# Routed-block gathers: twenty staging slots laid partly under w1_sb, clamped gather indices, and a fully unrolled expert pipeline

A Trainium2 kernel in raw Bass, reviewed for correctness before it was run.

## The reference

~~~python
import numpy as np
import jax
import jax.numpy as jnp
def _softmax(x, axis=-1):
    return jax.nn.softmax(x, axis=axis)
def _gelu(x):
    return jax.nn.gelu(x, approximate=True)
def _silu(x):
    return jax.nn.silu(x)
def _sigmoid(x):
    return jax.nn.sigmoid(x)
def _layernorm(x, axis=-1, eps=1e-05):
    m = jnp.mean(x, axis=axis, keepdims=True)
    v = jnp.var(x, axis=axis, keepdims=True)
    return (x - m) / jnp.sqrt(v + eps)
def _scatter_add(tgt, idx, src, axis=0):
    return tgt.at[idx].add(src)
def _segment_sum(src, seg, n):
    return jax.ops.segment_sum(src, seg, n)
kernel_name = 'mk_lm_tower_d1_tok_ids512_r4_99c064'
def setup_inputs(seed: int=0):
    np.random.seed(seed)
    _w = jnp.asarray
    def _rec_inputs():
        import jax
        import jax.numpy as jnp
        _rk = jax.random.key(seed)
        x = jax.random.randint(jax.random.fold_in(_rk, 1), (4, 512), 0, 12564, jnp.int32)
        return x
    x = _rec_inputs()
    def _L0_tok_setup():
        import jax, jax.numpy as jnp
        import numpy as np
        VOCAB = 50257
        PROJ_DIM = 128
        B, S = (8, 1024)
        key = jax.random.key(seed)
        kx, kw = jax.random.split(key)
        x = jax.random.randint(kx, (B, S), 0, VOCAB)
        W = jax.random.normal(kw, (PROJ_DIM, VOCAB), dtype=jnp.float32) * 0.02
        return {'x': x, 'W': W}
    _L0_tok_all = _L0_tok_setup()
    _L0_tok_in = {k: v for k, v in _L0_tok_all.items() if k in ('W',)}
    del _L0_tok_all
    def _L0_attn_setup():
        import jax, jax.numpy as jnp
        import numpy as np
        BATCH, SEQ, DIN, H, DOUT = (8, 512, 128, 128, 128)
        def _ssm(x, A, B, C):
            xb = jnp.einsum('btd,hd->bth', x, B)
            s0 = jnp.zeros((x.shape[0], A.shape[0]), dtype=x.dtype)
            def step(s, xb_t):
                s = jnp.tanh(s @ A.T + xb_t)
                return (s, s)
            _, states = jax.lax.scan(step, s0, jnp.swapaxes(xb, 0, 1))
            states = jnp.swapaxes(states, 0, 1)
            return jnp.einsum('bth,oh->bto', states, C)
        key = jax.random.key(seed)
        ks = jax.random.split(key, 8)
        s = 1.0 / np.sqrt(H)
        return {'x': jax.random.normal(ks[0], (BATCH, SEQ, DIN), dtype=jnp.float32), 'A': jax.random.normal(ks[1], (H, H), dtype=jnp.float32) * s, 'B': jax.random.normal(ks[2], (H, DIN), dtype=jnp.float32) * s, 'C': jax.random.normal(ks[3], (H, H), dtype=jnp.float32) * s, 'Wg': jax.random.normal(ks[4], (H, H), dtype=jnp.float32) * s, 'bg': jnp.zeros((H,), dtype=jnp.float32), 'Wo': jax.random.normal(ks[5], (DOUT, H), dtype=jnp.float32) * s, 'bo': jnp.zeros((DOUT,), dtype=jnp.float32)}
    _L0_attn_all = _L0_attn_setup()
    _L0_attn_in = {k: v for k, v in _L0_attn_all.items() if k in ('A', 'B', 'C', 'Wg', 'bg', 'Wo', 'bo')}
    del _L0_attn_all
    def _L0_ffn_setup():
        import jax, jax.numpy as jnp
        import numpy as np
        E = 8
        K = 1
        D = 128
        I = 512
        B, T = (2, 512)
        key = jax.random.key(seed)
        ks = jax.random.split(key, 7)
        s = 0.02
        x = jax.random.normal(ks[0], (B, T, D), jnp.float32)
        gate_w = jax.random.normal(ks[1], (E, D), jnp.float32) * s
        w1 = jax.random.normal(ks[2], (E, I, D), jnp.float32) * s
        w2 = jax.random.normal(ks[3], (E, D, I), jnp.float32) * s
        w3 = jax.random.normal(ks[4], (E, I, D), jnp.float32) * s
        sw1 = jax.random.normal(ks[5], (I, D), jnp.float32) * s
        sw2 = jax.random.normal(ks[6], (D, I), jnp.float32) * s
        return {'x': x, 'gate_w': gate_w, 'w1': w1, 'w2': w2, 'w3': w3, 'sw1': sw1, 'sw2': sw2}
    _L0_ffn_all = _L0_ffn_setup()
    _L0_ffn_in = {k: v for k, v in _L0_ffn_all.items() if k in ('gate_w', 'w1', 'w2', 'w3', 'sw1', 'sw2')}
    del _L0_ffn_all
    return {'x': x, 'L0_tok_W': _L0_tok_in['W'], 'L0_attn_A': _L0_attn_in['A'], 'L0_attn_B': _L0_attn_in['B'], 'L0_attn_C': _L0_attn_in['C'], 'L0_attn_Wg': _L0_attn_in['Wg'], 'L0_attn_bg': _L0_attn_in['bg'], 'L0_attn_Wo': _L0_attn_in['Wo'], 'L0_attn_bo': _L0_attn_in['bo'], 'L0_ffn_gate_w': _L0_ffn_in['gate_w'], 'L0_ffn_w1': _L0_ffn_in['w1'], 'L0_ffn_w2': _L0_ffn_in['w2'], 'L0_ffn_w3': _L0_ffn_in['w3'], 'L0_ffn_sw1': _L0_ffn_in['sw1'], 'L0_ffn_sw2': _L0_ffn_in['sw2']}
def reference(x, L0_tok_W, L0_attn_A, L0_attn_B, L0_attn_C, L0_attn_Wg, L0_attn_bg, L0_attn_Wo, L0_attn_bo, L0_ffn_gate_w, L0_ffn_w1, L0_ffn_w2, L0_ffn_w3, L0_ffn_sw1, L0_ffn_sw2):
    import jax
    import jax.numpy as jnp
    def _L0_tok_ref(x, W):
        import jax, jax.numpy as jnp
        import numpy as np
        VOCAB = 50257
        PROJ_DIM = 128
        B, S = (8, 1024)
        return jnp.take(W.T, x, axis=0)
    def _L0_attn_ref(x, A, B, C, Wg, bg, Wo, bo):
        import jax, jax.numpy as jnp
        import numpy as np
        BATCH, SEQ, DIN, H, DOUT = (8, 512, 128, 128, 128)
        def _ssm(x, A, B, C):
            xb = jnp.einsum('btd,hd->bth', x, B)
            s0 = jnp.zeros((x.shape[0], A.shape[0]), dtype=x.dtype)
            def step(s, xb_t):
                s = jnp.tanh(s @ A.T + xb_t)
                return (s, s)
            _, states = jax.lax.scan(step, s0, jnp.swapaxes(xb, 0, 1))
            states = jnp.swapaxes(states, 0, 1)
            return jnp.einsum('bth,oh->bto', states, C)
        h = _ssm(x, A, B, C)
        gated = jax.nn.sigmoid(jnp.einsum('bth,gh->btg', h, Wg) + bg) * h
        return jnp.einsum('bth,oh->bto', gated, Wo) + bo
    def _L0_ffn_ref(x, gate_w, w1, w2, w3, sw1, sw2):
        import jax, jax.numpy as jnp
        import numpy as np
        E = 8
        K = 1
        D = 128
        I = 512
        B, T = (2, 512)
        xf = x.reshape(-1, D)
        logits = xf @ gate_w.T
        wts, idx = jax.lax.top_k(logits, K)
        wts = jax.nn.softmax(wts, axis=-1)
        comb = jnp.einsum('nke,nk->ne', jax.nn.one_hot(idx, E, dtype=xf.dtype), wts)
        h = jax.nn.silu(jnp.einsum('nd,eid->nei', xf, w1)) * jnp.einsum('nd,eid->nei', xf, w3)
        y = jnp.einsum('nei,edi->nd', h * comb[:, :, None], w2)
        y = y + jax.nn.gelu(xf @ sw1.T, approximate=False) @ sw2.T
        return y.reshape(x.shape)
    h = _L0_tok_ref(x, L0_tok_W)
    h = h + _L0_attn_ref(_layernorm(h, axis=-1), L0_attn_A, L0_attn_B, L0_attn_C, L0_attn_Wg, L0_attn_bg, L0_attn_Wo, L0_attn_bo)
    h = h + _L0_ffn_ref(_layernorm(h, axis=-1), L0_ffn_gate_w, L0_ffn_w1, L0_ffn_w2, L0_ffn_w3, L0_ffn_sw1, L0_ffn_sw2)
    return h
_drawn_inputs = setup_inputs
def setup_inputs(seed=0):
    import zlib
    import numpy as np
    out = dict(_drawn_inputs(seed))
    spreads = {'L0_attn_bg': (0.0, 0.1), 'L0_attn_bo': (0.0, 0.1)}
    factors = {}
    for name, (base, spread) in spreads.items():
        noise = np.random.default_rng([zlib.crc32(name.encode()), seed]).standard_normal(out[name].shape)
        drawn = base * np.exp(spread * noise) if base else spread * noise
        out[name] = jnp.asarray(drawn.astype(out[name].dtype))
    for name, factor in factors.items():
        out[name] = (out[name] * factor).astype(out[name].dtype)
    return out
~~~

## The kernel before

This version passed the check below.

Parts that the change does not touch are left out, as marked.

~~~python
from contextlib import ExitStack
import numpy as np
import concourse.bass as bass
from concourse import mybir
P = 128
BATCH, SEQ = 4, 512
EXPERTS, INNER = 8, 512
CHUNK = 16
CHUNKS = SEQ // CHUNK
WARM = 40
MEET = 5
COLS = CHUNKS * BATCH
PADK = -(-WARM // CHUNK)
XB = PADK + CHUNKS
XW = BATCH * XB
STEPS = WARM + CHUNK
MAIN = (1 + WARM) * COLS
ROWS = BATCH * SEQ
TILES = ROWS // P
GROUPS = TILES // 4
GC = 4 * P
PPP = 2
PAIRS = TILES // 2
PC = 2 * P
MAX_STEP = 32
HIGH_STEP = MAX_STEP + 6
FIRST_TILE = -WARM % CHUNK
IC = INNER // P
PARTS = 8
UPS = 4
WEIGHTS = 6
BLOCKS = TILES + EXPERTS - 1
RING = 4
INVERT_AT = 0
FEW = BLOCKS // RING * RING
X_SCALE = 2.0 ** 8
EPS = 1e-5
TOL = 2.0 ** -18
F32 = mybir.dt.float32
I32 = mybir.dt.int32
F16 = mybir.dt.float16
ALU = mybir.AluOpType
ACT = mybir.ActivationFunctionType
AX = mybir.AxisListType
C_IDENT, C_RANK, C_ONES, C_REV, C_CARRY, C_BLOCK, C_POW = 0, 128, 256, 384, 512, 640, 824
C_END = 840
C_LANE, C_NTH, C_ROW, C_SPARE, C_LATE = 0, 128, 151, 167, 190
def shape_constants():
    c = np.zeros((P, C_END), np.float32)
# ... lines 50 to 53 left out
    c[:, C_REV:C_REV + P] = np.tile(EXPERTS - np.arange(EXPERTS), TILES)
    c[:, C_CARRY:C_CARRY + P] = np.tile(np.arange(TILES) > 0, EXPERTS)
    c[:, C_BLOCK:C_BLOCK + BLOCKS * EXPERTS] = np.repeat(np.arange(BLOCKS), EXPERTS)
    c[:, C_POW:C_POW + TILES] = -0.5
    return c
def index_constants():
    c = np.zeros((P, C_LATE), np.float32)
# ... lines 61 to 63 left out
    c[:, C_ROW:C_ROW + TILES] = q * TILES + t + 1
    c[:, C_SPARE:C_SPARE + BLOCKS] = ROWS + k * P + q + 1
    return c
def build(nc, tok, consts, places, emb, sq, bg, bo, gate, w1, w3, w2, sw1, sw2, out, x_rows):
    with ExitStack() as ctx:
        def sb(name, shape, dt=F32):
            return ctx.enter_context(nc.sbuf_tensor(name, shape, dt))
        def sem(name):
            return ctx.enter_context(nc.semaphore(name))
        bank = [ctx.enter_context(nc.psum_tensor(f"bank{i}", [P, 512], F32)) for i in range(8)]
        turned = (bank[4], bank[7])
        tok_sb = sb("tok_sb", [P, TILES], I32)
        cst = sb("cst", [P, C_END])
        late = sb("late", [P, C_LATE])
# ... lines 78 to 117 left out
        agree = sb("agree", [1, 1])
        agree_i = sb("agree_i", [1, 1], I32)
        wgc = sb("wgc", [P, P])
        gate_t = sb("gate_t", [P, 2, PC])
# ... lines 122 to 127 left out
        norm2 = sb("norm2", [P, 4, P])
        rows = sb("rows", [P, TILES, 2 * P], F16)
        x_ffn = sb("x_ffn", [P, 2, TILES * P], F16)
        ET = EXPERTS * TILES
        logits = sb("logits", [P, ET])
# ... lines 133 to 140 left out
        place_own = sb("place_own", [P, ET])
        blocks_i0 = sb("blocks_i0", [P, EXPERTS], I32)
        blocks_i = sb("blocks_i", [P, EXPERTS], I32)
        blocks_end = sb("blocks_end", [P, EXPERTS])
        blocks_start = sb("blocks_start", [P, EXPERTS])
        slot_f = sb("slot_f", [P, TILES])
        slot_i = sb("slot_i", [P, TILES], I32)
        past = sb("past", [1, BLOCKS * EXPERTS])
        block_expert_f = sb("block_expert_f", [1, BLOCKS])
        block_expert = sb("block_expert", [1, BLOCKS], I32)
        few_blocks = sb("few_blocks", [1, 1], I32)
        lane_i, nth_i = (sb(n, [P, TILES], I32) for n in ("lane_i", "nth_i"))
        nth_hot = sb("nth_hot", [P, TILES, BLOCKS], F16)
        nth_row = sb("nth_row", [P, TILES, BLOCKS], F16)
        spare = sb("spare", [P, BLOCKS])
        row_of = sb("row_of", [P, BLOCKS], I32)
        ups = (bank[0], bank[1], bank[5], bank[6])
        lane_hot = w1_sb[:, 2 * INNER:2 * INNER + TILES * P // 2].bitcast(F16).rearrange("q (t p) -> q t p", p=P)
        act_hi, act_lo = (w[:, 0:TILES * P * IC // 2].bitcast(F16).rearrange("i (g n j) -> i g n j", g=GROUPS, n=IC)
                          for w in (states, w3_sb))
        xblk = sb("xblk", [P, RING, 2 * P], F16)
        xblk_t = sb("xblk_t", [P, 2, 2 * P], F16)
        silu, prod = (w3_sb[:, i * 2 * INNER:(i + 1) * 2 * INNER].rearrange("i (u j) -> i u j", u=2) for i in range(2))
        out_part = sb("out_part", [P, 2, P])
        prod_hi, prod_lo = (w1_sb[:, i * INNER:(i + 1) * INNER].bitcast(F16).rearrange("i (u j) -> i u j", u=2)
                            for i in range(2))
        out_blk = [sb(f"out_blk{i}", [P, P]) for i in range(RING)]
        tok_in, small_in = sem("tok_in"), sem("small_in")
        w_in = [sem(f"w_in{j}") for j in range(3 * PARTS)]
        max_ready, max_turned, diag_ready, max_spread, scales_ready, ident16_ready = (
            sem(n) for n in ("max_ready", "max_turned", "diag_ready", "max_spread", "scales_ready", "ident16_ready"))
        w_high, sh_split, w_split = sem("w_high"), sem("sh_split"), sem("w_split")
        sh_weights_in = sem("sh_weights_in")
        late_in, blank = sem("late_in"), sem("blank")
        gathered = [sem(f"gathered{n}") for n in range(PAIRS)]
        dve_step = sem("dve_step")
        var_ready, rstd_ready, norm_ready = sem("var_ready"), sem("rstd_ready"), sem("norm_ready")
        norm_turned, x_ready, pads_zero = sem("norm_turned"), sem("x_ready"), sem("pads_zero")
        pre_ready, state_ready = sem("pre_ready"), sem("state_ready")
        close_ready, close_turned, agree_ready = sem("close_ready"), sem("close_turned"), sem("agree_ready")
        seq_pre, seq_state, seq_kept = sem("seq_pre"), sem("seq_state"), sem("seq_kept")
        bg_ready, resid_ready = sem("bg_ready"), sem("resid_ready")
        wgc_done, wgc_ready, c_done, wg_done, tanh_ready, gated_ready, wo_done, attn_ready = (
            sem(n) for n in ("wgc_done", "wgc_ready", "c_done", "wg_done", "tanh_ready", "gated_ready", "wo_done",
                             "attn_ready"))
        var2_ready, rstd2_ready, rows_ready, rows_turned, xffn_ready, logits_done = (
            sem(n) for n in ("var2_ready", "rstd2_ready", "rows_ready", "rows_turned", "xffn_ready", "logits_done"))
        norm2_ready, rows_high = sem("norm2_ready"), sem("rows_high")
        onehot_ready, counts_done, hots_ready, inverse_done, index_ready, experts_ready = (
            sem(n) for n in ("onehot_ready", "counts_done", "hots_ready", "inverse_done", "index_ready",
                             "experts_ready"))
        x_stored = sem("x_stored")
        up_done, gelu_done, act_high, down_done, base_ready, base_stored = (
            sem(n) for n in ("up_done", "gelu_done", "act_high", "down_done", "base_ready", "base_stored"))
        act_low = sem("act_low")
        xblk_in = [sem(f"xblk_in{i}") for i in range(RING)]
        out_stored = [sem(f"out_stored{i}") for i in range(RING)]
        blk_turned, xt_ready, h_done, silu_ready, prod_ready = (
            sem(n) for n in ("blk_turned", "xt_ready", "h_done", "silu_ready", "prod_ready"))
        prod_turned, prod_high, prod_low, y_done, part_ready, outb_ready = (
            sem(n) for n in ("prod_turned", "prod_high", "prod_low", "y_done", "part_ready", "outb_ready"))
        block = ctx.enter_context(nc.Block())
        def pipelined(eng, body, lag):
            eng.wait_ge(experts_ready, 1)
            few = eng.value_load(few_blocks[0:1, 0:1], min_val=0, max_val=1)
            lo = 2 * RING
            hi = lo + (BLOCKS - lo) // RING * RING
            assert hi == FEW
            for k in range(lo):
                body(k, k % RING, k, BLOCKS)
            with eng.Fori(0, (hi - lo) // RING) as m:
                for v in range(RING):
                    body(m * RING + (lo + v), v, None, BLOCKS)
            for is_few, end in ((0, BLOCKS), (1, FEW)):
                with eng.If(few == is_few):
                    for k in range(hi, end + lag):
                        body(k, k % RING, k, end)
        def pair_tiles(n):
            t = (FIRST_TILE + 2 * n) % TILES
            return (t, t + 1)
        def part(j):
            width = EXPERTS * INNER // PARTS
            return slice(j % PARTS * width, (j % PARTS + 1) * width)
        def ts4(n):
            return slice(n % 2 * 2, n % 2 * 2 + 2)
        def ring_count(k, v):
            return (k - v) * (16 // RING) + 16
        x_at = x_in[:].rearrange("h (p b k) -> h p b k", p=CHUNK, b=BATCH)
        by_batch = lambda ap: ap.rearrange("h (b c) -> h b c", b=BATCH)
        scale, unscale = scale_i[:].bitcast(F32), unscale_i[:].bitcast(F32)
        silu_in, prod_scale, y_unscale, gelu_in, act_scale, base_unscale = (factor[:, i:i + 1] for i in range(6))
        @block.sync
        def _(sp):
            def per_tile(rows_of, g):
                return rows_of.rearrange("(q t) d -> q t d", t=TILES)[:, 4 * g:4 * g + 4, :]
            sp.dma_start(tok_sb[:], tok).then_inc(tok_in, 16)
            sp.dma_start(cst[:], consts).then_inc(small_in, 16)
# ... lines 238 to 244 left out
            for j in range(3 * PARTS):
                if 1 + j < PAIRS:
                    sp.wait_ge(gathered[1 + j], 32)
                w_sb, w = ((w1_sb, w1), (w3_sb, w3), (w2_sb, w2))[j // PARTS]
                sp.dma_start(w_sb[:, part(j)], w[:, part(j)]).then_inc(w_in[j], 16)
            sp.dma_start(late[:], places).then_inc(late_in, 16)
            for g in range(GROUPS):
                sp.wait_ge(rows_ready, 2 * g + 2)
                sp.dma_start(per_tile(x_rows, g), rows[:, 4 * g:4 * g + 4, :]).then_inc(x_stored, 16)
            for g in range(GROUPS):
                sp.wait_ge(base_ready, g + 1)
                sp.dma_start(per_tile(out[0:ROWS, :], g), attn_out[:, 4 * g:4 * g + 4, :]).then_inc(base_stored, 16)
            sp.wait_ge(base_stored, 16 * GROUPS)
        @block.gpsimd
        def _(pool):
            pool.memset(xblk[:], 0.0).then_inc(blank, 1)
            pool.wait_ge(tok_in, 16)
            for n in range(PAIRS + 2):
                if n < PAIRS:
                    for t in pair_tiles(n):
                        pool.indirect_dma_start(out=emb_rows[:, t, :], out_offset=None, in_=emb,
                                                in_offset=bass.IndirectOffsetOnAxis(ap=tok_sb[:, t:t + 1], axis=0),
                                                ).then_inc(gathered[n], 16)
                if n >= 2:
                    t0 = pair_tiles(n - 2)[0]
                    if n == 2:
                        pool.wait_ge(small_in, 80)
                    pool.wait_ge(var_ready, n - 1)
                    pool.tensor_tensor(rstd[:, t0:t0 + 2], vareps[:, t0:t0 + 2], cst[:, C_POW:C_POW + 2], ALU.pow
                                       ).then_inc(rstd_ready, 1)
            pool.wait_ge(norm_ready, TILES)
            for g in range(GROUPS):
                ts = slice(4 * g, 4 * g + 4)
                pool.tensor_tensor(emb_rows[:, ts, :], emb_rows[:, ts, :],
                                   bo_sb[:].unsqueeze(1).to_broadcast([P, 4, P]), ALU.add).then_inc(resid_ready, 1)
            for s in range(PAIRS + 1):
                if s < PAIRS:
                    ts = slice(2 * s, 2 * s + 2)
                    pool.wait_ge(var2_ready, s + 1)
                    pool.tensor_tensor(rstd2[:, ts], vareps2[:, ts], cst[:, C_POW:C_POW + 2], ALU.pow
                                       ).then_inc(rstd2_ready, 1)
                if s >= 1:
                    n = s - 1
                    ts = slice(2 * n, 2 * n + 2)
                    pool.wait_ge(rows_high, n + 1)
                    pool.tensor_tensor(rows[:, ts, P:2 * P], norm2[:, ts4(n), :], rows[:, ts, 0:P], ALU.subtract
                                       ).then_inc(rows_ready, 1)
            pool.wait_ge(blank, 1)
            pool.wait_ge(x_stored, 16 * GROUPS)
            pool.wait_ge(index_ready, 1)
            last_row = pool.to_reg(ROWS - 1)
            def take_block(k):
                if k >= RING:
                    pool.wait_ge(blk_turned, k - RING + 1)
                pool.indirect_dma_start(out=xblk[:, k % RING, :], out_offset=None, in_=x_rows,
                                        in_offset=bass.IndirectOffsetOnAxis(ap=row_of[:, k:k + 1], axis=0),
                                        bounds_check=last_row, oob_is_err=False).then_inc(xblk_in[k % RING], 16)
            def add_block(k):
                pool.wait_ge(outb_ready, k + 1)
                pool.indirect_dma_start(out=out, out_offset=bass.IndirectOffsetOnAxis(ap=row_of[:, k:k + 1], axis=0),
                                        in_=out_blk[k % RING][:], in_offset=None, compute_op=ALU.add
                                        ).then_inc(out_stored[k % RING], 16)
            for k in range(RING):
                take_block(k)
            pool.wait_ge(experts_ready, 1)
            few = pool.value_load(few_blocks[0:1, 0:1], min_val=0, max_val=1)
            pool.wait_ge(base_stored, 16 * GROUPS)
            for k in range(FEW):
                if k + RING < BLOCKS:
                    take_block(k + RING)
                add_block(k)
            with pool.If(few == 0):
                for k in range(FEW, BLOCKS):
                    add_block(k)
                for v in range(RING):
                    pool.wait_ge(out_stored[v], 16 * len(range(v, BLOCKS, RING)))
            for v in range(RING):
                pool.wait_ge(out_stored[v], 16 * len(range(v, FEW, RING)))
                pool.wait_ge(xblk_in[v], 16 * len(range(v, BLOCKS, RING)))
        @block.tensor
        def _(pe):
            pe.wait_ge(small_in, 80)
            pe.matmul(bank[4][:, 0:P], c_nat, wgt, start=True, stop=True).then_inc(wgc_done, 1)
            def turn_pair(n):
                if n >= 2:
                    pe.wait_ge(x_ready, n - 1)
                for i in range(2):
                    pe.wait_ge(norm_ready, 2 * n + i + 1)
                    mm = pe.transpose(bank[2 + n % 2][:, i * P:(i + 1) * P], norm_rows[:, n % 2 * 2 + i, :], ident)
                mm.then_inc(norm_turned, 1)
            turn_pair(0)
            pe.wait_ge(pads_zero, 1)
            for i in range(STEPS):
                if i < CHUNK and i % PPP == 0:
# ... lines 339 to 341 left out
                pre = bank[i % 2][:, 0:COLS]
                pe.matmul(by_batch(pre), bt, x_at[:, p, :, PADK - shift:XB - shift], start=True, stop=False)
                pe.wait_ge(state_ready, i + 1)
                pe.matmul(pre, at, states[:, i * COLS:(i + 1) * COLS], start=False, stop=True).then_inc(pre_ready, 1)
                if i % PPP == 0 and i // PPP + 1 < PAIRS:
                    turn_pair(i // PPP + 1)
# ... lines 348 to 357 left out
                if i == STEPS - 2:
                    pe.wait_ge(agree_ready, 1)
                    ok = pe.value_load(agree_i[0:1, 0:1], min_val=0, max_val=1)
            with pe.If(ok == 0):
                pe.wait_ge(state_ready, 1 + STEPS)
                with pe.Fori(0, CHUNKS) as c:
                    for p in range(CHUNK):
                        pre = bank[p % 2][:, 0:BATCH]
                        pe.matmul(pre.unsqueeze(2), bt, x_at[:, p, :, bass.ds(c + PADK, 1)], start=True, stop=False)
                        pe.wait_ge(seq_state, c * CHUNK + (p + 1))
                        pe.matmul(pre, at, piece[:, (p - 1) % CHUNK, :], start=False, stop=True).then_inc(seq_pre, 1)
                pe.wait_ge(seq_kept, CHUNKS)
            pe.wait_ge(wgc_ready, 1)
# ... lines 371 to 380 left out
            def up(n):
# ... lines 382 to 384 left out
                for j, (a, b) in enumerate(halves):
                    mm = pe.matmul(ups[n % UPS][:], sw1_hl[:, a, i * P:(i + 1) * P], x_ffn[:, b, g * GC:(g + 1) * GC],
                                   start=(j == 0), stop=(j == 2))
                mm.then_inc(up_done, 1)
            gate(0)
            for s in range(PAIRS + 5):
# ... lines 391 to 397 left out
                if 0 <= s - 1 < PAIRS:
# ... lines 399 to 402 left out
                    for i in range(2):
                        mm = pe.matmul(bank[4 + n % 2][:, i * P:(i + 1) * P], gated[:, n % 2, i * P:(i + 1) * P], wot,
                                       start=True, stop=True)
                    mm.then_inc(wo_done, 1)
                if 0 <= s - 4 < PAIRS:
                    n = s - 4
# ... lines 409 to 411 left out
                    for h in range(2):
                        for i in range(2):
                            mm = pe.transpose(bank[6][:].bitcast(F16)[:, (2 * h + i) * P:(2 * h + i + 1) * P],
                                              rows[:, 2 * n + i, h * P:(h + 1) * P], ident16[:])
                    mm.then_inc(rows_turned, 1)
                if 0 <= s - 5 < PAIRS:
                    n = s - 5
                    pe.wait_ge(xffn_ready, n + 1)
                    for t in range(2 * n, 2 * n + 2):
                        for h in range(2):
                            mm = pe.matmul(bank[7][:, t * 2 * EXPERTS:(t + 1) * 2 * EXPERTS],
                                           x_ffn[:, h, t * P:(t + 1) * P], gate_hl[:].rearrange("d h e -> d (h e)"),
                                           start=(h == 0), stop=(h == 1))
                    if n == PAIRS - 1:
                        mm.then_inc(logits_done, 1)
                if PAIRS <= s < PAIRS + 2:
                    if s == PAIRS:
                        pe.wait_ge(gated_ready, PAIRS)
                    up(s - PAIRS)
            def down(m):
# ... lines 432 to 436 left out
                for i in range(IC):
                    for j, (a, b) in enumerate(halves):
                        mm = pe.matmul(bank[2 + g % 2][:, t * P:(t + 1) * P],
                                       (act_hi, act_lo)[a][:, g, i, t * P:(t + 1) * P],
                                       sw2_hl[:, b, i * P:(i + 1) * P],
                                       start=(i == 0 and j == 0), stop=(i == IC - 1 and j == 2))
                if t == 3:
                    mm.then_inc(down_done, 1)
            pe.wait_ge(attn_ready, PAIRS)
            up(2)
# ... lines 447 to 451 left out
                up(n)
            for m in range(TILES):
                if m + IC + UPS < GROUPS * IC:
                    up(m + IC + UPS)
                down(m)
                if m == INVERT_AT:
                    pe.wait_ge(hots_ready, 1)
                    for t in range(TILES):
                        mm = pe.matmul(bank[4][:, 0:BLOCKS], lane_hot[:, t, :], nth_row[:, t, :],
                                       start=(t == 0), stop=(t == TILES - 1))
                    mm.then_inc(inverse_done, 1)
            pe.wait_ge(w_split, 3)
            pe.wait_ge(experts_ready, 1)
            pe.wait_ge(base_ready, GROUPS - 1)
            def turn_block(k, v, static):
                pe.wait_ge(xblk_in[v], ring_count(k, v))
                if static is None or static >= 1:
                    pe.wait_ge(xt_ready, k)
                for h in range(2):
                    mm = pe.transpose(bank[5][:].bitcast(F16)[:, h * P:(h + 1) * P], xblk[:, v, h * P:(h + 1) * P],
                                      ident16[:])
                mm.then_inc(blk_turned, 1)
            expert_of = [pe.alloc_register(f"expert_of{v}") for v in range(RING)]
            def load_expert(k, v):
                pe.reg_load(expert_of[v], block_expert[0:1, bass.ds(k, 1)])
            def step(k, v, static, end):
                live = lambda d: static is None or 0 <= static - d < end
                u = v % 2
                if live(0):
                    e = pe.snap(expert_of[v], min_val=0, max_val=EXPERTS - 1)
                    pe.wait_ge(xt_ready, k + 1)
                    if static == 1:
                        pe.wait_ge(base_ready, GROUPS)
                    if static is None or static >= 2:
                        pe.wait_ge(prod_ready, k - 1)
                    for w_hl, hb in ((w1_hl, bank[u]), (w3_hl, bank[2 + u])):
                        w = w_hl[:].rearrange("d h c -> d (h c)")
                        for j, (a, b) in enumerate(halves):
                            mm = pe.matmul(hb[:], xblk_t[:, u, b * P:(b + 1) * P],
                                           w[:, bass.ds(e * INNER + a * EXPERTS * INNER, INNER)],
                                           start=(j == 0), stop=(j == 2))
                        mm.then_inc(h_done, 1)
                if live(-1):
                    load_expert(k + 1, (v + 1) % RING)
                    turn_block(k + 1, (v + 1) % RING, None if static is None else static + 1)
                if live(1):
                    pe.wait_ge(prod_ready, k)
                    if static is None or static >= 3:
                        pe.wait_ge(prod_low, k - 2)
                    for i in range(IC):
                        mm = pe.transpose(turned[1 - u][:, i * P:(i + 1) * P], prod[:, 1 - u, i * P:(i + 1) * P], ident)
                    mm.then_inc(prod_turned, 1)
                if live(2):
                    e2 = pe.snap(expert_of[(v - 2) % RING], min_val=0, max_val=EXPERTS - 1)
# ... lines 506 to 509 left out
                    for i in range(IC):
                        at_i = e2 * (2 * INNER) + 2 * i * P
                        for a, width in ((0, 2 * P), (1, P)) if i == 0 else ((1, P), (0, 2 * P)):
                            mm = pe.matmul(bank[6][:, 0:width], (prod_hi, prod_lo)[a][:, u, i * P:(i + 1) * P],
                                           w[:, bass.ds(at_i, width)],
                                           start=(i == 0 and a == 0), stop=(i == IC - 1 and a == 0))
                    mm.then_inc(y_done, 1)
            load_expert(0, 0)
            turn_block(0, 0, 0)
            pipelined(pe, step, 2)
        @block.scalar
        def _(act):
# ... lines 522 to 566 left out
            for s in range(PAIRS + 4):
# ... lines 568 to 579 left out
                if s == PAIRS:
                    act.wait_ge(w_split, 1)
                    shared(0)
            for n in range(1, GROUPS * IC + 1):
                shared(n)
            def take_turned(k, u):
                act.wait_ge(blk_turned, k + 1)
                act.activation(xblk_t[:, u, :], bank[5][:].bitcast(F16)[:, 0:2 * P], ACT.Copy).then_inc(xt_ready, 1)
            def step(k, v, static, end):
                live = lambda d: static is None or 0 <= static - d < end
                u = v % 2
# ... lines 591 to 605 left out
        def _(dve):
# ... lines 607 to 617 left out
            def statistics(src, st, mv, ve, tiles, ready, unit=1.0):
# ... lines 619 to 624 left out
                ts = slice(tiles[0], tiles[-1] + 1)
                dve.tensor_scalar(ve[:, ts], mv[:, ts, 1], EPS, unit, ALU.add, ALU.mult).then_inc(ready, 1)
            def normalise(dst, src, mv, rs, tiles, n, ready):
                for i, t in enumerate(tiles):
# ... lines 629 to 658 left out
            then_wait(ins)
            dve.tensor_reduce(max_rows[:, 0:3], part_max[:], AX.X, ALU.max).then_inc(max_ready, 1)
            dve.wait_ge(max_turned, 1)
            then_wait(dve.tensor_reduce(max_col[:], bank[5][0:WEIGHTS, 0:P], AX.X, ALU.max))
            dve.tensor_scalar(max_diag[:], ident[0:WEIGHTS, 0:WEIGHTS], max_col[:], None, ALU.mult).then_inc(diag_ready, 1)
            dve.wait_ge(max_spread, 1)
            then_wait(dve.tensor_copy(max_all[:], bank[6][:, 0:WEIGHTS]))
            then_wait(dve.tensor_scalar(max_exp[:], max_all[:].bitcast(I32), 0x7F800000, None, ALU.bitwise_and))
            then_wait(dve.tensor_scalar(max_exp_in[:], max_exp[:], float(97 << 23), float(167 << 23), ALU.max, ALU.min))
            then_wait(dve.tensor_scalar(scale_i[:], max_exp_in[:], -1.0, float(268 << 23), ALU.mult, ALU.add))
            then_wait(dve.tensor_scalar(unscale_i[:], scale_i[:], -1.0, float(254 << 23), ALU.mult, ALU.add))
            dve.tensor_scalar(silu_in, unscale[:, 0:1], 1 / X_SCALE, None, ALU.mult)
            dve.tensor_scalar(prod_scale, scale[:, 0:1], 2.0 ** -29 / X_SCALE, None, ALU.mult)
# ... lines 672 to 679 left out
            for c, w, hl, ready in ((3, sw1_sb, sw1_hl, sh_split), (4, sw2_sb, sw2_hl, sh_split),
                                    (5, gate_sb, gate_hl, sh_split), (0, w1_sb, w1_hl, w_split)):
                then_wait(dve.tensor_scalar(hl[:, 0, :], w[:], scale[:, c:c + 1], None, ALU.mult))
                dve.scalar_tensor_tensor(out=hl[:, 1, :], in0=w[:], scalar=scale[:, c:c + 1], in1=hl[:, 0, :],
                                         op0=ALU.mult, op1=ALU.subtract).then_inc(ready, 1)
            def low_part(lo, hi, w, c, j):
                dve.wait_ge(w_high, (c - 1) * EXPERTS + j + 1)
                ins = dve.scalar_tensor_tensor(out=lo, in0=w, scalar=scale[:, c:c + 1], in1=hi,
                                               op0=ALU.mult, op1=ALU.subtract)
                if j == EXPERTS - 1:
                    ins.then_inc(w_split, 1)
            def w3_low(j):
                cols = slice(j * INNER, (j + 1) * INNER)
# ... lines 693 to 710 left out
            for s in range(PAIRS + 2):
                if s < PAIRS:
# ... lines 713 to 717 left out
                    dve.scalar_tensor_tensor(out=gated[:, n % 2, :], in0=gate_t[:, n % 2, :], scalar=1.0,
                                             in1=bank[n % 2][:, 0:PC], op0=ALU.add, op1=ALU.mult).then_inc(gated_ready, 1)
                if 0 <= s - 1 < PAIRS:
                    n = s - 1
# ... lines 722 to 749 left out
            both = bank[7][:, 0:2 * ET].rearrange("q (t h e) -> q t e h", h=2, e=EXPERTS)
            then_wait(dve.tensor_reduce(te(logits[:]), both, AX.X, ALU.add))
            then_wait(dve.tensor_reduce(top[:], te(logits[:]), AX.X, ALU.max))
            then_wait(dve.tensor_tensor(te(is_top[:]), te(logits[:]), over(top[:]), ALU.is_ge))
            then_wait(dve.tensor_tensor(rev_top[:], is_top[:], rev, ALU.mult))
            then_wait(dve.tensor_reduce(first_rev[:], te(rev_top[:]), AX.X, ALU.max))
            dve.tensor_tensor(et(onehot[:]), te(rev), over(first_rev[:]), ALU.is_equal).then_inc(onehot_ready, 1)
            act_low_half(0)
# ... lines 758 to 760 left out
            then_wait(dve.tensor_tensor_scan(upto[:], cst[:, C_CARRY:C_CARRY + ET], bank[4][:, 0:ET], 0.0,
                                             ALU.mult, ALU.add))
            counts = upto[:].rearrange("q (e t) -> q e t", e=EXPERTS)[:, :, TILES - 1]
            dve.tensor_scalar(blocks_i0[:], counts, float(P - 1), None, ALU.add)
            then_wait(dve.tensor_tensor(place[:], bank[4][:, P:P + ET], upto[:], ALU.add))
            act_low_half(2)
            then_wait(dve.tensor_scalar(blocks_i[:], blocks_i0[:], 7, None, ALU.logical_shift_right))
            then_wait(dve.tensor_tensor_scan(blocks_end[:], cst[:, C_ONES:C_ONES + EXPERTS], blocks_i[:], 0.0,
                                             ALU.mult, ALU.add))
            then_wait(dve.tensor_tensor(blocks_start[:], blocks_end[:], blocks_i[:], ALU.subtract))
            e_t = lambda ap: ap.rearrange("q (e t) -> q e t", e=EXPERTS)
            then_wait(dve.scalar_tensor_tensor(out=e_t(place_all[:]),
                                               in0=blocks_start[:].unsqueeze(2).to_broadcast([P, EXPERTS, TILES]),
                                               scalar=float(P), in1=e_t(place[:]), op0=ALU.mult, op1=ALU.add))
            then_wait(dve.tensor_tensor(place_own[:], place_all[:], onehot[:], ALU.mult))
            act_low_half(3)
            then_wait(dve.tensor_reduce(slot_f[:], et(place_own[:]), AX.X, ALU.add))
            then_wait(dve.tensor_copy(slot_i[:], slot_f[:]))
            dve.tensor_scalar(lane_i[:], slot_i[:], P - 1, None, ALU.bitwise_and)
            then_wait(dve.tensor_scalar(nth_i[:], slot_i[:], 7, None, ALU.logical_shift_right))
            lanes = late[:, C_LANE:C_LANE + P].unsqueeze(1).to_broadcast([P, TILES, P])
            nths = late[:, C_NTH:C_NTH + BLOCKS].unsqueeze(1).to_broadcast([P, TILES, BLOCKS])
            row_no = late[:, C_ROW:C_ROW + TILES].unsqueeze(2).to_broadcast([P, TILES, BLOCKS])
            dve.wait_ge(late_in, 16)
            then_wait(dve.tensor_tensor(nth_hot[:], nths, nth_i[:].unsqueeze(2).to_broadcast([P, TILES, BLOCKS]),
                                        ALU.is_equal))
            dve.tensor_tensor(nth_row[:], nth_hot[:], row_no, ALU.mult)
            dve.tensor_tensor(lane_hot[:], lanes, lane_i[:].unsqueeze(2).to_broadcast([P, TILES, P]),
                              ALU.is_equal).then_inc(hots_ready, 1)
            act_low_half(4)
            dve.wait_ge(inverse_done, 1)
            then_wait(dve.scalar_tensor_tensor(out=spare[:], in0=bank[4][:, 0:BLOCKS], scalar=0.0,
                                               in1=late[:, C_SPARE:C_SPARE + BLOCKS], op0=ALU.is_equal, op1=ALU.mult))
            dve.scalar_tensor_tensor(out=row_of[:], in0=bank[4][:, 0:BLOCKS], scalar=-1.0, in1=spare[:],
                                     op0=ALU.add, op1=ALU.add).then_inc(index_ready, 1)
            k_e = lambda ap: ap.rearrange("q (k e) -> q k e", e=EXPERTS)
            then_wait(dve.tensor_tensor(k_e(past[:]), k_e(cst[0:1, C_BLOCK:C_BLOCK + BLOCKS * EXPERTS]),
                                        blocks_end[0:1, :].unsqueeze(1).to_broadcast([1, BLOCKS, EXPERTS]), ALU.is_ge))
            then_wait(dve.tensor_reduce(block_expert_f[:], k_e(past[:]), AX.X, ALU.add))
            dve.tensor_scalar(few_blocks[:], blocks_end[0:1, EXPERTS - 1:EXPERTS], float(FEW), None, ALU.is_le)
            dve.tensor_scalar(block_expert[:], block_expert_f[:], float(EXPERTS - 1), None, ALU.min
                              ).then_inc(experts_ready, 1)
            def take_down(g):
                ts = slice(4 * g, 4 * g + 4)
                dve.wait_ge(down_done, g + 1)
                dve.scalar_tensor_tensor(out=attn_out[:, ts, :],
                                         in0=bank[2 + g % 2][:].rearrange("q (t d) -> q t d", t=4),
                                         scalar=base_unscale, in1=attn_out[:, ts, :], op0=ALU.mult, op1=ALU.add
                                         ).then_inc(base_ready, 1)
            for n in range(5, GROUPS * IC):
# ... lines 811 to 815 left out
            for g in range(1, GROUPS):
                take_down(g)
            def step(k, v, static, end):
                live = lambda d: static is None or 0 <= static - d < end
                u, w = v % 2, (v - 2) % RING
                if live(0):
# ... lines 822 to 839 left out
                if live(2):
# ... lines 841 to 843 left out
                    if static is None or static - 2 >= RING:
                        dve.wait_ge(out_stored[w], ring_count(k - 2 - RING, w))
                    dve.scalar_tensor_tensor(out=out_blk[w][:], in0=bank[6][:, 0:P], scalar=y_unscale,
                                             in1=out_part[:, u, :], op0=ALU.mult, op1=ALU.add).then_inc(outb_ready, 1)
            pipelined(dve, step, 2)
_ARGS = ("tok", "consts", "places", "emb", "sq", "bg", "bo", "gate", "w1", "w3", "w2", "sw1", "sw2")
def kernel(x, L0_tok_W, L0_attn_A, L0_attn_B, L0_attn_C, L0_attn_Wg, L0_attn_bg, L0_attn_Wo, L0_attn_bo,
# ... lines 851 to 871 left out
    aps = [nc.dram_tensor(n, arrays[n].shape, mybir.dt.from_np(arrays[n].dtype), kind="ExternalInput").ap()
           for n in _ARGS]
    out = nc.dram_tensor("out", (ROWS + BLOCKS * P, P), F32, kind="ExternalOutput").ap()
    x_rows = nc.dram_tensor("x_rows", (ROWS, 2 * P), F16).ap()
# ... lines 876 to 879 left out
~~~

## The change

The change gathers the token rows of the first twenty expert blocks as soon as their indices exist, instead of keeping only four gathers ahead of TensorE. Sixteen extra staging slots are laid over the upper half of `w1_sb`, which is free once w1 has been split into high and low fp16 parts. A separate index tensor `row_in` clamps empty lanes to row 0, so the staging buffer needs neither a clearing memset nor a bounds check. The expert loop is unrolled in Python so that each block has a static slot and its own arrival semaphore, and the last three blocks are gathered only when more than twenty blocks are in use.

~~~diff
--- before.py
+++ after.py
@@ -30,8 +30,10 @@
 UPS = 4
 WEIGHTS = 6
 BLOCKS = TILES + EXPERTS - 1
 RING = 4
+SLOTS = 20
+BESIDE = 4
 INVERT_AT = 0
 FEW = BLOCKS // RING * RING
 X_SCALE = 2.0 ** 8
 EPS = 1e-5
@@ -152,14 +154,18 @@
         lane_i, nth_i = (sb(n, [P, TILES], I32) for n in ("lane_i", "nth_i"))
         nth_hot = sb("nth_hot", [P, TILES, BLOCKS], F16)
         nth_row = sb("nth_row", [P, TILES, BLOCKS], F16)
         spare = sb("spare", [P, BLOCKS])
-        row_of = sb("row_of", [P, BLOCKS], I32)
+        row_of, row_in = (sb(n, [P, BLOCKS], I32) for n in ("row_of", "row_in"))
         ups = (bank[0], bank[1], bank[5], bank[6])
         lane_hot = w1_sb[:, 2 * INNER:2 * INNER + TILES * P // 2].bitcast(F16).rearrange("q (t p) -> q t p", p=P)
         act_hi, act_lo = (w[:, 0:TILES * P * IC // 2].bitcast(F16).rearrange("i (g n j) -> i g n j", g=GROUPS, n=IC)
                           for w in (states, w3_sb))
-        xblk = sb("xblk", [P, RING, 2 * P], F16)
+        xblk_beside = sb("xblk", [P, BESIDE, 2 * P], F16)
+        xblk_under = w1_sb[:, 4 * INNER:].bitcast(F16).rearrange("q (k d) -> q k d", d=2 * P)
+        def xblk(k):
+            v = k % SLOTS
+            return xblk_beside[:, v, :] if v < BESIDE else xblk_under[:, v - BESIDE, :]
         xblk_t = sb("xblk_t", [P, 2, 2 * P], F16)
         silu, prod = (w3_sb[:, i * 2 * INNER:(i + 1) * 2 * INNER].rearrange("i (u j) -> i u j", u=2) for i in range(2))
         out_part = sb("out_part", [P, 2, P])
         prod_hi, prod_lo = (w1_sb[:, i * INNER:(i + 1) * INNER].bitcast(F16).rearrange("i (u j) -> i u j", u=2)
@@ -170,9 +176,9 @@
         max_ready, max_turned, diag_ready, max_spread, scales_ready, ident16_ready = (
             sem(n) for n in ("max_ready", "max_turned", "diag_ready", "max_spread", "scales_ready", "ident16_ready"))
         w_high, sh_split, w_split = sem("w_high"), sem("sh_split"), sem("w_split")
         sh_weights_in = sem("sh_weights_in")
-        late_in, blank = sem("late_in"), sem("blank")
+        late_in = sem("late_in")
         gathered = [sem(f"gathered{n}") for n in range(PAIRS)]
         dve_step = sem("dve_step")
         var_ready, rstd_ready, norm_ready = sem("var_ready"), sem("rstd_ready"), sem("norm_ready")
         norm_turned, x_ready, pads_zero = sem("norm_turned"), sem("x_ready"), sem("pads_zero")
@@ -192,9 +198,9 @@
         x_stored = sem("x_stored")
         up_done, gelu_done, act_high, down_done, base_ready, base_stored = (
             sem(n) for n in ("up_done", "gelu_done", "act_high", "down_done", "base_ready", "base_stored"))
         act_low = sem("act_low")
-        xblk_in = [sem(f"xblk_in{i}") for i in range(RING)]
+        xblk_in = [sem(f"xblk_in{k}") for k in range(BLOCKS)]
         out_stored = [sem(f"out_stored{i}") for i in range(RING)]
         blk_turned, xt_ready, h_done, silu_ready, prod_ready = (
             sem(n) for n in ("blk_turned", "xt_ready", "h_done", "silu_ready", "prod_ready"))
         prod_turned, prod_high, prod_low, y_done, part_ready, outb_ready = (
@@ -202,19 +208,13 @@
         block = ctx.enter_context(nc.Block())
         def pipelined(eng, body, lag):
             eng.wait_ge(experts_ready, 1)
             few = eng.value_load(few_blocks[0:1, 0:1], min_val=0, max_val=1)
-            lo = 2 * RING
-            hi = lo + (BLOCKS - lo) // RING * RING
-            assert hi == FEW
-            for k in range(lo):
+            for k in range(FEW):
                 body(k, k % RING, k, BLOCKS)
-            with eng.Fori(0, (hi - lo) // RING) as m:
-                for v in range(RING):
-                    body(m * RING + (lo + v), v, None, BLOCKS)
             for is_few, end in ((0, BLOCKS), (1, FEW)):
                 with eng.If(few == is_few):
-                    for k in range(hi, end + lag):
+                    for k in range(FEW, end + lag):
                         body(k, k % RING, k, end)
         def pair_tiles(n):
             t = (FIRST_TILE + 2 * n) % TILES
             return (t, t + 1)
@@ -256,9 +256,8 @@
                 sp.dma_start(per_tile(out[0:ROWS, :], g), attn_out[:, 4 * g:4 * g + 4, :]).then_inc(base_stored, 16)
             sp.wait_ge(base_stored, 16 * GROUPS)
         @block.gpsimd
         def _(pool):
-            pool.memset(xblk[:], 0.0).then_inc(blank, 1)
             pool.wait_ge(tok_in, 16)
             for n in range(PAIRS + 2):
                 if n < PAIRS:
                     for t in pair_tiles(n):
@@ -288,40 +287,40 @@
                     ts = slice(2 * n, 2 * n + 2)
                     pool.wait_ge(rows_high, n + 1)
                     pool.tensor_tensor(rows[:, ts, P:2 * P], norm2[:, ts4(n), :], rows[:, ts, 0:P], ALU.subtract
                                        ).then_inc(rows_ready, 1)
-            pool.wait_ge(blank, 1)
             pool.wait_ge(x_stored, 16 * GROUPS)
+            pool.wait_ge(w_split, 1)
+            pool.wait_ge(inverse_done, 1)
             pool.wait_ge(index_ready, 1)
-            last_row = pool.to_reg(ROWS - 1)
             def take_block(k):
-                if k >= RING:
-                    pool.wait_ge(blk_turned, k - RING + 1)
-                pool.indirect_dma_start(out=xblk[:, k % RING, :], out_offset=None, in_=x_rows,
-                                        in_offset=bass.IndirectOffsetOnAxis(ap=row_of[:, k:k + 1], axis=0),
-                                        bounds_check=last_row, oob_is_err=False).then_inc(xblk_in[k % RING], 16)
+                if k >= SLOTS:
+                    pool.wait_ge(blk_turned, k - SLOTS + 1)
+                pool.indirect_dma_start(out=xblk(k), out_offset=None, in_=x_rows,
+                                        in_offset=bass.IndirectOffsetOnAxis(ap=row_in[:, k:k + 1], axis=0),
+                                        ).then_inc(xblk_in[k], 16)
             def add_block(k):
                 pool.wait_ge(outb_ready, k + 1)
                 pool.indirect_dma_start(out=out, out_offset=bass.IndirectOffsetOnAxis(ap=row_of[:, k:k + 1], axis=0),
                                         in_=out_blk[k % RING][:], in_offset=None, compute_op=ALU.add
                                         ).then_inc(out_stored[k % RING], 16)
-            for k in range(RING):
+            for k in range(FEW):
                 take_block(k)
             pool.wait_ge(experts_ready, 1)
             few = pool.value_load(few_blocks[0:1, 0:1], min_val=0, max_val=1)
             pool.wait_ge(base_stored, 16 * GROUPS)
+            pool.wait_ge(index_ready, 2)
             for k in range(FEW):
-                if k + RING < BLOCKS:
-                    take_block(k + RING)
                 add_block(k)
             with pool.If(few == 0):
+                for k in range(FEW, BLOCKS):
+                    take_block(k)
                 for k in range(FEW, BLOCKS):
                     add_block(k)
                 for v in range(RING):
                     pool.wait_ge(out_stored[v], 16 * len(range(v, BLOCKS, RING)))
             for v in range(RING):
                 pool.wait_ge(out_stored[v], 16 * len(range(v, FEW, RING)))
-                pool.wait_ge(xblk_in[v], 16 * len(range(v, BLOCKS, RING)))
         @block.tensor
         def _(pe):
             pe.wait_ge(small_in, 80)
             pe.matmul(bank[4][:, 0:P], c_nat, wgt, start=True, stop=True).then_inc(wgc_done, 1)
@@ -463,13 +462,13 @@
             pe.wait_ge(w_split, 3)
             pe.wait_ge(experts_ready, 1)
             pe.wait_ge(base_ready, GROUPS - 1)
             def turn_block(k, v, static):
-                pe.wait_ge(xblk_in[v], ring_count(k, v))
+                pe.wait_ge(xblk_in[k], 16)
                 if static is None or static >= 1:
                     pe.wait_ge(xt_ready, k)
                 for h in range(2):
-                    mm = pe.transpose(bank[5][:].bitcast(F16)[:, h * P:(h + 1) * P], xblk[:, v, h * P:(h + 1) * P],
+                    mm = pe.transpose(bank[5][:].bitcast(F16)[:, h * P:(h + 1) * P], xblk(k)[:, h * P:(h + 1) * P],
                                       ident16[:])
                 mm.then_inc(blk_turned, 1)
             expert_of = [pe.alloc_register(f"expert_of{v}") for v in range(RING)]
             def load_expert(k, v):
@@ -788,8 +787,9 @@
             dve.tensor_tensor(lane_hot[:], lanes, lane_i[:].unsqueeze(2).to_broadcast([P, TILES, P]),
                               ALU.is_equal).then_inc(hots_ready, 1)
             act_low_half(4)
             dve.wait_ge(inverse_done, 1)
+            dve.tensor_scalar(row_in[:], bank[4][:, 0:BLOCKS], -1.0, 0.0, ALU.add, ALU.max).then_inc(index_ready, 1)
             then_wait(dve.scalar_tensor_tensor(out=spare[:], in0=bank[4][:, 0:BLOCKS], scalar=0.0,
                                                in1=late[:, C_SPARE:C_SPARE + BLOCKS], op0=ALU.is_equal, op1=ALU.mult))
             dve.scalar_tensor_tensor(out=row_of[:], in0=bank[4][:, 0:BLOCKS], scalar=-1.0, in1=spare[:],
                                      op0=ALU.add, op1=ALU.add).then_inc(index_ready, 1)
~~~

## The check

The check is the build for the chip, then a run in the instruction-level simulator with its race detector on. The run must end, and the outputs must be finite and agree with the reference within bounds. The ways it can end:

A. it passes
B. a data race: two accesses to the same memory (SBUF, PSUM or DRAM) that nothing orders, a PSUM bank conflict among them
C. a semaphore race: a wait that different increments can meet, or an increment or clear that is not ordered with a wait and can change what the wait sees
D. deadlock or hang: instructions wait on each other for ever, whether the build finds the cycle, the simulator stops, or the run times out
E. NaN or inf turns up in an output or on the way
F. wrong values: finite, but they differ from the reference by more than the check allows
G. a read of memory that was never written or still holds another tile's data, or an access out of bounds
H. the build refuses the kernel: no space, an operand or instruction that the hardware rules do not allow, or a check of the builder such as low-precision accumulation
I. the chip stops the program with an error

## The review, before the run

**Gather issue against PE consumption (least trusted).** The constants are `BLOCKS = 16 + 8 - 1 = 23`, `FEW = 23 // 4 * 4 = 20` and `SLOTS = 20`.

- GpSimd now issues `take_block(k)` for k = 0..19 up front. It then runs `add_block(k)` for k = 0..19. Only after that, inside `with pool.If(few == 0):`, does it issue `take_block` for 20, 21 and 22.
- The old code issued all 23 gathers unconditionally, blocks 4..22 through `if k + RING < BLOCKS: take_block(k + RING)`.
- On the consumer side, `pipelined` runs `for k in range(FEW): body(k, k % RING, k, BLOCKS)`, with `end = BLOCKS` and outside any `If`.
- PE's `step` looks one block ahead: `if live(-1): load_expert(k + 1, ...); turn_block(k + 1, ...)`. At k = 19, `live(-1)` tests `0 <= 20 < 23`, which is true.
- So PE always executes `turn_block(20)`, whose first line is `pe.wait_ge(xblk_in[20], 16)`.

With `few == 1`, nothing ever increments `xblk_in[20]`, and PE waits for ever.

With `few == 0`, the gather of block 20 comes after `add_block(19)`, which needs `outb_ready >= 20`.
- PE computes y of block k-2 in `live(2)`, which comes after `live(-1)` in the same step.
- When PE stops in step 19, the last finished y is block 16, from step 18, so `outb_ready` stands at 17.
- GpSimd is held in `add_block(17)` on `outb_ready >= 18`. That needs y of block 17, which sits behind PE's wait on `xblk_in[20]`.
- The cycle is PE → gather 20 → `add_block(17)` → DVE output of block 17 → PE.

Both branches hang, so the routing in the data does not matter.

**Overlay of staging on w1_sb.** `w1_sb[:, 4 * INNER:]` is columns 2048..4095 in fp32, which is 4096 fp16, or 16 slots of 256. With `BESIDE = 4` that gives 20. `prod_hi` and `prod_lo` use columns 0..1023 and `lane_hot` uses 1024..2047, so the visible overlays are disjoint. The w1 split reads finish before the first `w_split` increment, and GpSimd has `pool.wait_ge(w_split, 1)`. The remaining risk is an overlay in the parts left out.

**Slot reuse.** Only blocks 20..22 reuse a slot, and `pool.wait_ge(blk_turned, k - SLOTS + 1)` covers that. It is safe in itself.

**`index_ready`.** It has two increments, both from DVE in order: `row_in`, then `row_of`. GpSimd waits for 1 before the gathers and for 2 before the scatter-adds. This is safe.

**`bank[4]`.** `row_in` is one more DVE read of the inverse result, after `dve.wait_ge(inverse_done, 1)`. PE's later transposes into that bank are behind `experts_ready`, which DVE raises afterwards. This is safe.

**Indices and uninitialised reads.** Filled lanes hold row + 1 and empty lanes hold 0. Add -1 then max 0 gives a row in 0..2047, so every gather is in bounds and writes all 128 lanes. Dropping the memset is sound. Empty lanes compute on row 0 and land in the spare rows past `ROWS` through `row_of`.

**Semaphores.** Each `xblk_in[k]` has one 16-step increment and one wait for 16, so completions of different DMAs no longer share a counter. Counting those shown, the total rises from about 112 to about 130, below the 256 on the core, of which some are reserved.

**Space and registers.** `xblk_beside` has the old size, and `row_in` adds 92 bytes per partition. Unrolling makes more `pe.snap` calls, a small build risk.

**Tail.** For `few == 1`, k = 20 and 21 run with `end = 20`. Only `live(1)` and `live(2)` hold, which is right. The fault is at k = 19, which still uses `end = BLOCKS`.

**Numerics.** The matmul splits and scales are unchanged.

Chances: A 3%, B 2%, C 1%, D 89%, E 0%, F 1%, G 1%, H 3%, I 0%.

Forecast: D.

## The result

The version deadlocked.

~~~text
DeadlockException: Deadlock detected!
simulate(): machine quiescent with 8 timeline(s) still parked — deadlock:
  core 0 I-2612: parked on SemWait { wait: SyncWait { sync_type: semaphore, id: 212, ant_name: Some("xblk_in20"), wait_mode: sem_ge_imm, wait_value: Some(16), wait_reg: None }, receive_overhead_ns: 12 }
  core 0 I-3546: parked on SemWait { wait: SyncWait { sync_type: semaphore, id: 219, ant_name: Some("blk_turned"), wait_mode: sem_ge_imm, wait_value: Some(21), wait_reg: None }, receive_overhead_ns: 8 }
  core 0 I-3548: parked on DeviceAcquire { device: Engine { engine: Activation, component: WAIT_STAGE }, role: OTHER, parts: DeviceParts { mask: 65535, mode: 0 } }
  core 0 I-361: parked on SemWait { wait: SyncWait { sync_type: semaphore, id: 229, ant_name: Some("outb_ready"), wait_mode: sem_ge_imm, wait_value: Some(18), wait_reg: None }, receive_overhead_ns: 8 }
  core 0 I-4282: parked on SemWait { wait: SyncWait { sync_type: semaphore, id: 227, ant_name: Some("y_done"), wait_mode: sem_ge_imm, wait_value: Some(18), wait_reg: None }, receive_overhead_ns: 7 }
  core 0 I-4284: parked on DeviceAcquire { device: Engine { engine: DVE, component: WAIT_STAGE }, role: OTHER, parts: DeviceParts { mask: 65535, mode: 0 } }
  core 0 I-4286: parked on DeviceAcquire { device: Engine { engine: DVE, component: WAIT_STAGE }, role: OTHER, parts: DeviceParts { mask: 65535, mode: 0 } }
  core 0 I-4367: parked on SemWait { wait: SyncWait { sync_type: semaphore, id: 97, ant_name: Some("barrier_Pool_Activation_PE_DVE_SP_release"), wait_mode: sem_ge_imm, wait_value: Some(1), wait_reg: None }, receive_overhead_ns: 0 }
  Core 0: PE waits for PL, PL waits for DVE, DVE waits for PE.
  The program has branches, so an instruction said to be still to come may never run.
  Core 0: PE is stuck at I-2612 (EventSemaphore, just before kernel.py:470): xblk_in20 (Sem212) is 0 and must be >= 16. PL I-376 (DMACopy, kernel.py:298) would add 16, but comes 8 instructions after I-361, where PL is stuck.
  Core 0: PL is stuck at I-361 (RegisterMove, just before kernel.py:303): outb_ready (Sem229) is 17 and must be >= 18. DVE I-4287 (TensorScalarPtr, kernel.py:846) would add 1, but comes 3 instructions after I-4282, where DVE is stuck; 7 more instructions would add to it.
  Core 0: DVE is stuck at I-4282 (TensorScalarPtr, kernel.py:830): y_done (Sem227) is 17 and must be >= 18. PE I-2656 (Matmult, kernel.py:512) would add 1, but comes 21 instructions after I-2612, where PE is stuck; 7 more instructions would add to it.
[cut]
~~~

## The repair

A later version passed the same check. Against the failing version:

~~~diff
--- before.py
+++ after.py
@@ -203,23 +203,23 @@
         out_stored = [sem(f"out_stored{i}") for i in range(RING)]
         blk_turned, xt_ready, h_done, silu_ready, prod_ready = (
             sem(n) for n in ("blk_turned", "xt_ready", "h_done", "silu_ready", "prod_ready"))
         prod_turned, prod_high, prod_low, y_done, part_ready, outb_ready = (
             sem(n) for n in ("prod_turned", "prod_high", "prod_low", "y_done", "part_ready", "outb_ready"))
         block = ctx.enter_context(nc.Block())
         def pipelined(eng, body, lag):
             eng.wait_ge(experts_ready, 1)
             few = eng.value_load(few_blocks[0:1, 0:1], min_val=0, max_val=1)
-            for k in range(FEW):
+            for k in range(FEW - 1):
                 body(k, k % RING, k, BLOCKS)
             for is_few, end in ((0, BLOCKS), (1, FEW)):
                 with eng.If(few == is_few):
-                    for k in range(FEW, end + lag):
+                    for k in range(FEW - 1, end + lag):
                         body(k, k % RING, k, end)
         def pair_tiles(n):
             t = (FIRST_TILE + 2 * n) % TILES
             return (t, t + 1)
         def part(j):
             width = EXPERTS * INNER // PARTS
             return slice(j % PARTS * width, (j % PARTS + 1) * width)
         def ts4(n):
             return slice(n % 2 * 2, n % 2 * 2 + 2)
~~~

## Which parts matter

Each of these was run through the same check:

- only the part of the repair at lines 212 to 212 (from `for k in range(FEW):`) of the failing version: deadlocked, as before
- only the part of the repair at lines 216 to 216 (from `for k in range(FEW, end + lag):`) of the failing version: deadlocked, as before

## Why

The fault lies between the look-ahead in PE's `step` and the place where GpSimd now issues the gather of block 20. `for k in range(FEW):` runs `body(k, k % RING, k, BLOCKS)` for k = 0..19, outside any `If`. In PE's step, `if live(-1):` at k = 19 tests `0 <= 20 < 23` and holds, so `turn_block(20, ...)` starts with `pe.wait_ge(xblk_in[k], 16)` for k = 20.

The only increment of `xblk_in[20]` comes from `take_block(20)`. On GpSimd that call stands inside `with pool.If(few == 0):`, after the whole loop `for k in range(FEW):` of `add_block`.

In code order:

- PE's `live(2)` stands after `live(-1)` in a step, and step s finishes y of block s-2. Steps 2..18 give 17 increments of `y_done`. The 18th, for block 17, stands in step 19 behind the wait on `xblk_in[20]`.
- DVE waits for `y_done` >= 18, ahead of its 18th increment of `outb_ready`.
- GpSimd's `add_block(17)` waits with `pool.wait_ge(outb_ready, k + 1)`, which is 18. The gather of block 20 comes later in its code.

These are the tool's numbers: `xblk_in20` is 0, `y_done` is 17 and `outb_ready` is 17. The wait on `blk_turned` >= 21, on Activation by `take_turned`, only follows from PE's stall. GpSimd stops before its `If`, so the message is the same for either value of `few`. With `few == 1` the gather would never run at all.

The earlier version had the same look-ahead. It also issued all 23 gathers without a condition, `take_block(20)` at k = 16 ahead of `add_block(16)`.

The repair takes step 19 out of the common loop and puts it in the branches. With `few == 1` it runs with `end = 20`, `0 <= 20 < 20` is false, and nobody waits for block 20. Both lines are needed, as the runs of parts show:

- Line 216 alone leaves the first loop at `range(FEW)`, so step 19 still runs there with `BLOCKS` and meets the same wait.
- Line 212 alone leaves step 19 out on every engine that runs `pipelined`. By the printed PE lines, with `few == 1` step 20 then waits for `prod_ready` >= 20 while block 19 was never computed. With `few == 0` it waits for `xt_ready` >= 21 while block 20 was never turned. The message of that run is not shown.

The repair cures the path with `few == 1` only. With `few == 0`, step 19 still runs with `end = BLOCKS` and waits for the gather of block 20, which still stands after `add_block(17)` on GpSimd. By the code that cycle is unchanged. Since the repaired version passed, its run evidently took `few == 1`; the other branch was not run. Routing that needs 21 or more blocks, that is at least 21 * 128 - 2048 = 640 padded lanes, should still hang.

A repair for both paths would keep the two repaired lines and also move `take_block` 20..22 into a `pool.If(few == 0)` of their own before the common `add_block` loop (not run). Those gathers wait only for `blk_turned` 1, 2 and 3, which need no scatter-add.

The overlay on `w1_sb`, the clamped `row_in` and the dropped memset have nothing to do with this fault: the repair leaves them as they are, and the version passes.

## On a chip

A chip would hang too: PE waits on a semaphore whose only increment stands behind GpSimd's own wait, or is never issued. This rests on the code, and the Trainium skill's "Debugging Trainium Hangs" lists an unsatisfiable set of semaphore waits as a cause of kernel hangs.

## The review in hindsight

The review was right, on the letter and on the cause. The deciding step was to evaluate the look-ahead at the last common trip: "At k = 19, `live(-1)` tests `0 <= 20 < 23`, which is true." It set this against the producer of `xblk_in[20]`, which it had placed behind `add_block(19)` and under a condition.

Its counts, `outb_ready` at 17 and GpSimd held on 18, are those of the tool. It also placed `live(2)` after `live(-1)` before saying who waits for whom, which is what closes the cycle.

Its statement that both branches hang fits the code, but the run cannot tell them apart, because GpSimd stops before its `If`. That analysis also shows that moving step 19 into the branches leaves the path with `few == 0` as it was.

## What to carry to other kernels

When a producer moves under a condition or later in an engine's queue, find every consumer that looks ahead, and evaluate its guard at the last trip before the branch. If trip k waits for item k + 1 and that item is produced only under a condition, trip k has to run its wait under the same condition, or the item has to be produced without it; then the order in the producer's queue is still to be checked. Check each value of the branch on its own, including the order within the producer's queue: a passing run exercises only the branch its data takes.
